# A change to a kernel

A Trainium2 kernel in Tile. Each change is traced through the code before it is run; then its result is given, and at the end why.

## The inputs

The reference program's inputs, by name, type and shape:

~~~text
x: float32 [8, 512, 256]
ctx_1024: float32 [8, 64, 256]
mask_BxSxS2_ik1: int32 [8, 512, 64]
L0_attn_W_q: float32 [256, 256]
L0_attn_W_k: float32 [256, 256]
L0_attn_W_v: float32 [256, 256]
L0_attn_W_o: float32 [256, 256]
L0_attn_W_down_kv: float32 [256, 64]
L0_attn_W_up_k: float32 [64, 256]
L0_attn_W_up_v: float32 [64, 256]
L0_ffn_W_exp: float32 [256, 1024]
L0_ffn_b_exp: float32 [1024]
L0_ffn_up_weights: float32 [10, 512, 2, 2]
L0_ffn_up_bias: float32 [1024]
L0_ffn_down_weights: float32 [10, 512, 2, 2]
L0_ffn_W_con: float32 [1024, 256]
L0_ffn_b_con: float32 [256]
L0_ffn_down_bias: float32 [256]
L1_attn_wq: float32 [1024, 256]
L1_attn_w_kv_down: float32 [128, 256]
L1_attn_w_k_up: float32 [1024, 128]
L1_attn_w_v_up: float32 [1024, 128]
L1_attn_wo: float32 [256, 1024]
L1_xattn_Wq1: float32 [256, 512]
L1_xattn_Wk1: float32 [256, 512]
L1_xattn_Wv1: float32 [256, 512]
L1_xattn_Wk2: float32 [256, 512]
L1_xattn_Wv2: float32 [256, 512]
L1_xattn_Wo: float32 [512, 256]
L1_xattn_bo: float32 [256]
L1_ffn_gamma: float32 [256]
L1_ffn_beta: float32 [256]
L1_ffn_router_w: float32 [8, 256]
L1_ffn_W1: float32 [8, 256, 1024]
L1_ffn_W2: float32 [8, 1024, 256]
~~~

## The kernel

This version passes the check below. Parts that the changes do not touch are left out, as marked.

~~~python
from contextlib import ExitStack, contextmanager
from functools import partial
import numpy as np
import concourse.bass as bass
import concourse.tile as tile
from concourse import mybir
from concourse._compat import with_exitstack
from concourse.masks import make_identity
F32 = mybir.dt.float32
I32 = mybir.dt.int32
AF = mybir.ActivationFunctionType
ALU = mybir.AluOpType
AX = mybir.AxisListType
PSUM = bass.MemoryType.PSUM
P = 128
S = 512
D = 256
S2 = 64
NT = S // P
KC = D // P
NEG = -1.0e30
LN_EPS = 1e-5
PE = mybir.EngineType.PE
ALL = {PE, mybir.EngineType.Activation, mybir.EngineType.DVE, mybir.EngineType.Pool}
SLOT = 2048
TILES = 2
def _pipeline(units, stages, later=None, pieces=1):
    units = list(units)
    stages = [s if isinstance(s, tuple) else (k, s) for k, s in enumerate(stages)]
    for step in range(len(units) + max(k for k, _ in stages)):
        for k, stage in stages:
            if 0 <= step - k < len(units):
                stage(*units[step - k])
        for _ in range(pieces):
            if later:
                later.pop(0)()
    while later:
        later.pop(0)()
@with_exitstack
def decoder_kernel(ctx: ExitStack, tc: tile.TileContext, a: dict, out: bass.AP):
    nc = tc.nc
    NB = a["x"].shape[0]
    NE = a["mo_w1"].shape[0]
    REGION = NB * S
    ETILES = REGION // P
    DOUBLES, SINGLES = 2 * REGION // (TILES * P), NE - 1
    EARLY = 2 * (REGION - S) // (TILES * P) - (NE - 1)
    ROW = D + NE + 1
    pe, act, dve, pool, sp = nc.tensor, nc.scalar, nc.vector, nc.gpsimd, nc.sync
    const = ctx.enter_context(tc.tile_pool(name="const", bufs=1))
    ring = ctx.enter_context(tc.tile_pool(name="ring", bufs=8))
    work = ctx.enter_context(tc.tile_pool(name="work", bufs=2))
    pp = {}
    @contextmanager
    def psum(name, s, t, o):
        pool_of = partial(tc.tile_pool, space=PSUM, reuse_waits="tile")
        with (
            pool_of(name=f"ps_s{name}", bufs=s) as pp["s"],
            pool_of(name=f"ps_t{name}", bufs=t) as pp["t"],
            pool_of(name=f"ps_o{name}", bufs=o) as pp["o"],
        ):
            pp["one"] = o == 1
            yield
    def phase(name):
        return tc.tile_pool(name=name, bufs=2, side="right", reuse_waits="tile")
    def slot(name):
        return ring.tile([P, SLOT], F32, tag="slot", name=name)
    def s_tile(name):
        return pp["s"].tile([P, 2, 512], F32, tag="s", name=name)
    def t_tile(name):
        return pp["t"].tile([P, 4, P], F32, tag="t", name=name)
    def o_tile(name):
        return pp["o"].tile([P, 512], F32, tag="o", name=name)
    def u_tile(name):
        return t_tile(name).rearrange("p i n -> p (i n)") if pp["one"] else o_tile(name)
    n_evac = [0]
    def evac(dst, src):
        n_evac[0] += 1
        if n_evac[0] % 2:
            dve.tensor_copy(dst, src)
        else:
            act.copy(dst, src)
    ident = const.tile([P, P], F32, name="ident")
    make_identity(nc, ident)
    mhalf = const.tile([P, NT], F32, name="mhalf")
    pool.memset(mhalf, -0.5)
    one = const.tile([1, 1], F32, name="one")
    pool.memset(one, 1.0)
    row16 = const.tile([P, 4], F32, name="row16")
# ... lines 90 to 93 left out
    aug = const.tile([P, 1], F32, name="aug")
    dve.tensor_reduce(aug, row16, AX.X, ALU.add)
    noaug = const.tile([P, 1], F32, name="noaug")
    dve.tensor_scalar(noaug, aug, -1.0, 1.0, ALU.mult, ALU.add)
    xs = [const.tile([P, NT, D], F32, name=f"x{b}") for b in range(NB)]
    def load_x(b):
        sp.dma_start(out=xs[b], in_=a["x"][b].rearrange("(i p) d -> p i d", p=P))
    load_x(0)
    def rows(w):
        return w.rearrange("(c p) n -> p c n", p=P)
# ... lines 104 to 113 left out
    wo0 = const.tile([P, KC, D], F32, name="wo0")
# ... lines 115 to 130 left out
    wup = slot("wup").rearrange("p (c n) -> p c n", c=KC)
# ... lines 132 to 134 left out
    upb = const.tile([P, 8], F32, name="upb")
    sp.dma_start(out=upb, in_=a["ff_upb"].rearrange("(c p) -> p c", p=P))
    dnb = const.tile([P, D], F32, name="dnb")
    dnb2 = work.tile([P, D], F32, tag="r", name="dnb2", bufs=1)
# ... lines 139 to 141 left out
    bo1 = const.tile([P, D], F32, name="bo1")
    sp.dma_start(out=bo1, in_=a["xa_bo"].partition_broadcast(P))
    ctxT = const.tile([P, KC, NB * S2], F32, name="ctxT")
    sp.dma_start(out=ctxT, in_=rows(a["ctxT"]))
    small = const.tile([P, 16], F32, name="small")
    sp.dma_start(out=small, in_=a["small"])
    hmask, rev = small[:, 0:8], small[:, 8:16]
    def transposed(dst, src, width=D):
        for c in range(width // P):
            t = t_tile("tT")
            for i in range(NT):
                pe.transpose(t[:, i, :], src[:, i, c * P : (c + 1) * P], ident)
            evac(dst[:, c, :], t.rearrange("p i n -> p (i n)"))
    def x_transposed(b):
        xT = work.tile([P, KC, S], F32, tag="xT", name="xT")
        transposed(xT, xs[b])
        return xT
    def normed(dst, r, on_act=False, then=None):
        st = work.tile([P, NT, 6], F32, tag="st", name="st")
        mv = work.tile([P, NT, 2], F32, tag="mv", name="mv")
        ve = work.tile([P, NT], F32, tag="ve", name="ve")
        rs = work.tile([P, NT], F32, tag="rs", name="rs")
        for i in range(NT):
            dve.bn_stats(st[:, i, :], r[:, i, :])
            dve.bn_aggr(mv[:, i, :], st[:, i, :])
        dve.tensor_scalar(ve, mv[:, :, 1], LN_EPS, None, ALU.add)
        pool.tensor_tensor(rs, ve, mhalf, ALU.pow)
        def scaling(held=lambda instruction: instruction):
            if on_act:
                dve.scalar_tensor_tensor(ve, mv[:, :, 0], -1.0, rs, ALU.mult, ALU.mult)
            for i in range(NT):
                if on_act:
                    held(
                        act.activation(dst[:, i, :], r[:, i, :], AF.Identity, bias=ve[:, i : i + 1], scale=rs[:, i : i + 1])
                    )
                    continue
                dve.tensor_scalar(
                    dst[:, i, :], r[:, i, :], mv[:, i, 0:1], rs[:, i : i + 1], ALU.subtract, ALU.mult
                )
        if then is None:
            scaling()
        else:
            then.append(scaling)
    def r_tile():
        return work.tile([P, NT, D], F32, tag="r", name="r", bufs=1)
    def project_and_norm(b, lhs, w, n, plus, later=None):
        r = r_tile()
        def piece(i2):
# ... lines 190 to 208 left out
    def p_tile(n=S, bufs=3):
        return ph.tile([P, 2, n], F32, tag="p", name="p", bufs=bufs)
    def pt_tile(bufs=2):
        return ph.tile([P, 2, NT, P], F32, tag="pt", name="pt", bufs=bufs)
    def col(name, n):
        return work.tile([P, n], F32, tag=name, name=name, bufs=4)
    def masked_softmax(s, p, m, n, scale, sums, at):
        nm = col("nm", 2)
        for j in range(2):
# ... lines 218 to 232 left out
    def probs_transposed(p, pt, n):
        for j in range(2):
            t = t_tile("tP")
            for k in range(n):
                pe.transpose(t[:, k, :], p[:, j, k * P : (k + 1) * P], ident)
            evac(pt[j], t[:, 0:n, :])
    def butterfly_ops(bfly, bias_row, ahead=4):
        def in_turn(*operands):
            tc.keep_in_program_order(pool.tensor_tensor(*operands))
        def coef(name, k, at, rows_):
            w = bfly.tile([P, 512], F32, tag="coef", name="coef", bufs=ahead + 1)
            sp.dma_start(out=w[0:rows_], in_=a[name][k, at].partition_broadcast(rows_))
            return w
        def stage(name, k, ys, cross):
# ... lines 247 to 249 left out
            for y, rows_, n in ys:
                v = y.rearrange("p c (k two s) -> p c k two s", two=2, s=stride)
                va, vb = [[v[:, c, :, j, :] for c in range(n)] for j in range(2)]
                def temp(name):
                    t = bfly.tile([P, KC, 512], F32, tag=name, name=name, bufs=1)
                    return [t[0:rows_, c].rearrange("p (k s) -> p k s", s=stride) for c in range(n)]
                def scaled_by(dst, src, w, rows_=rows_):
                    in_turn(dst, src, w[0:rows_].rearrange("p (k s) -> p k s", s=stride), ALU.mult)
# ... lines 258 to 264 left out
        def stages():
            row = bias_row.unsqueeze(1)
            for k in range(10):
                yield from stage("ff_upw", k, ((wup, P, KC), (row, 1, 1)), (1, 2))
            for k in reversed(range(10)):
                yield from stage("ff_dnw", k, ((wdnT, P, KC),), (2, 1))
        waiting, coefs, last = [], 0, None
        for fetch, run, mult in stages():
            waiting.append((fetch and fetch(), run, mult))
            coefs += fetch is not None
            while coefs == ahead:
                w, run, mult = waiting.pop(0)
                if w is not None:
                    last, coefs = w, coefs - 1
                run(*([last] if mult else []))
                yield
        for w, run, mult in waiting:
            last = w if w is not None else last
            run(*([last] if mult else []))
            yield
    live = {}
    def qk_tiles():
        q = ph.tile([P, S], F32, tag="q", name="q")
        k = ph.tile([P, S], F32, tag="k", name="k")
        return q, k
    def l0_prepare(b):
        def turn(c):
            if c == 0:
                live["xT", b] = work.tile([P, KC, S], F32, tag="xT", name="xT")
            t = t_tile("tT")
            for i in range(NT):
                pe.transpose(t[:, i, :], xs[b][:, i, c * P : (c + 1) * P], ident)
            act.copy(live["xT", b][:, c, :], t.rearrange("p i n -> p (i n)"))
        def latent():
            xT = live["xT", b]
            latT = work.tile([P, S], F32, tag="lat", name="lat")
            o = t_tile("o_lat").rearrange("p i n -> p (i n)")
            for k in range(KC):
                pe.matmul(o[0:64, :], lhsT=wlat[:, k, :], rhs=xT[:, k, :], start=(k == 0), stop=(k == KC - 1))
            act.copy(latT[0:64, :], o[0:64, :])
            live["lat", b] = latT
# ... lines 306 to 322 left out
    def l0_project(b, g):
        xT, latT = live["xT", b], live["lat", b]
        q, k = qk_tiles()
        s = s_tile("s_qk")
        for c in range(KC):
            pe.matmul(s[:, 0, :], lhsT=wq0[:, c, g * P : (g + 1) * P], rhs=xT[:, c, :], start=(c == 0), stop=(c == KC - 1))
        pe.matmul(s[:, 1, :], lhsT=wupk[:, g * P : (g + 1) * P], rhs=latT[0:64, :], start=True, stop=True)
        act.copy(q, s[:, 0, :])
        act.activation(k, s[:, 1, :], AF.Identity, bias=aug)
        live["qk", b, g] = q, k
        live["mx", b, g] = col("mx", 16).rearrange("p (i j) -> p i j", i=NT)
        live["diag", b, g] = diags[g % 2]
# ... lines 335 to 367 left out
    def l0_shift(b, g):
# ... lines 369 to 377 left out
        made = []
        for name, x, tab in (("kr", k, rise), ("kf", k, fall), ("qf", q, fall), ("qr", q, rise)):
            t = ph.tile([P, S], F32, tag=name, name=name)
# ... lines 381 to 383 left out
    def l0_probs(b, g, kt):
# ... lines 385 to 398 left out
        for s in s2:
            pt = ph.tile([P, 2, S], F32, tag="pt", name="pt", bufs=3)
# ... lines 401 to 403 left out
    def l0_values(b, g, kt):
# ... lines 405 to 417 left out
        if kt == NT - 1:
            oT = ph.tile([P, S], F32, tag="oT", name="oT", bufs=1)
# ... lines 420 to 422 left out
    def l0_finish(b, g):
        if g == 0:
            live["att", b] = work.tile([P, NT, D], F32, tag="att", name="att")
        oT, att = live.pop(("oT", b, g)), live["att", b]
# ... lines 427 to 432 left out
        dve.tensor_tensor(
            att[:, :, g * 64 : (g + 1) * 64].rearrange("p i (h n) -> p i h n", h=4),
            t[:, :, :, 0:16],
            rsum.unsqueeze(3).to_broadcast([P, NT, 4, 16]),
            ALU.mult,
        )
    def l0_output(b):
        made = {}
        def turn(c):
            if c == 0:
                if b == NB - 1:
                    made["aT"] = work.tile([P, KC, S], F32, tag="xT", name="aT")
                else:
                    made["aT"] = ph.tile([P, KC, S], F32, tag="aT", name="aT", bufs=1)
            aT = made["aT"]
            t = t_tile("tT")
            for i in range(NT):
                pe.transpose(t[:, i, :], live["att", b][:, i, c * P : (c + 1) * P], ident)
            act.copy(aT[:, c, :], t.rearrange("p i n -> p (i n)"))
        def product(i2):
            if i2 == 0:
                made["r"] = r_tile()
            aT, r = made["aT"], made["r"]
            o = t_tile("o_out").rearrange("p (j i) n -> p j (i n)", j=2)
            for j in range(2):
                i = 2 * i2 + j
                for c in range(KC):
                    pe.matmul(
                        o[:, j, :], lhsT=aT[:, c, i * P : (i + 1) * P], rhs=wo0[:, c, :], start=(c == 0), stop=(c == KC - 1)
                    )
            dve.tensor_tensor(r[:, 2 * i2 : 2 * i2 + 2, :], o, xs[b][:, 2 * i2 : 2 * i2 + 2, :], ALU.add)
            if i2 == 1:
                normed(xs[b], r, on_act=True, then=None if b == NB - 1 else scalings)
        return [partial(turn, 0), partial(turn, 1), partial(product, 0), partial(product, 1)]
    with tc.tile_pool(name="bfly", bufs=1, side="right") as bfly, phase("l0_self") as ph, psum("a", 3, 1, 1):
        vaug = [ph.tile([P, NT, 288], F32, name=f"vaug{n}", bufs=1) for n in range(2)]
        mneg = ph.tile([P, NT, P], F32, name="mneg", bufs=1)
        pool.memset(mneg, 0.0)
        for n in range(2):
            pool.memset(vaug[n], 1.0)
        scored = slot("scored").rearrange("p (h n) -> p h n", h=4)
        diags = [slot(f"diag{i}").rearrange("p (i h n) -> p i h n", i=NT, h=4) for i in range(2)]
        bias_row = bfly.tile([1, 1024], F32, name="bias_row")
        sp.dma_start(out=bias_row, in_=a["ff_bexp"].rearrange("(o n) -> o n", o=1))
        butterfly = butterfly_ops(bfly, bias_row)
        units = [(b, g) for b in range(NB) for g in range(4)]
        later, scalings = [], []
        with tc.manual_schedule(engines={PE}):
            turn0, turn1, latent, values = l0_prepare(0)
            turn0()
            turn1()
            dve.tensor_tensor(wkT, wkT, wvT, ALU.add)
            o = o_tile("o_wlat")
            for c in range(KC):
                for k in range(KC):
# ... lines 488 to 493 left out
                    )
            act.copy(wlat.rearrange("p c n -> p (c n)"), o[:, 0 : KC * 64])
            latent()
            l0_project(*units[0])
# ... lines 498 to 539 left out
        for piece in later:
            piece()
        for scaling in scalings:
            scaling()
        unfinished = l0_output(NB - 1)
        for _ in butterfly:
            pass
        o = o_tile("o_bias")
        for f in range(8):
            pe.matmul(o[:, f : f + 1], lhsT=bias_row[0:1, f * P : (f + 1) * P], rhs=one, start=True, stop=True)
        dve.tensor_tensor(upb, o[:, 0:8], upb, ALU.add)
    ctx.enter_context(psum("b", 2, 3, 1))
    wqT = slot("wqT").rearrange("p (c n) -> p c n", c=KC)
# ... lines 553 to 559 left out
    def weights_of_layer_1():
        sp.dma_start(out=wqT, in_=rows(a["at_wqT"]))
        sp.dma_start(out=wkdT, in_=rows(a["at_wkdT"]))
        sp.dma_start(out=wkuT, in_=a["at_wkuT"])
        sp.dma_start(out=wvuT, in_=a["at_wvuT"])
        sp.dma_start(out=cs[:, 0, :], in_=a["rope"][0])
        for h in range(0, P, 32):
            sp.dma_start(out=cs[h : h + 32, 1, :], in_=a["rope"][1][h ^ 32 : (h ^ 32) + 32, :])
        sp.dma_start(out=causal, in_=a["causal"])
    def nothing(*_):
        pass
    def turned_x(b):
        xT = work.tile([P, KC, S], F32, tag="xT", name="xT")
        for c in range(KC):
            t = t_tile("tT")
            for i in range(NT):
                pe.transpose(t[:, i, :], xs[b][:, i, c * P : (c + 1) * P], ident)
            act.copy(xT[:, c, :], t.rearrange("p i n -> p (i n)"))
        return xT
    def l0x_keys(b):
        bd = ph.tile([P, KC, 8, S2], F32, tag="bd", name="bd")
        for c in range(KC):
            pool.tensor_tensor(
                bd[:, c],
                ctxT[:, c, b * S2 : (b + 1) * S2].unsqueeze(1).to_broadcast([P, 8, S2]),
                hmask.unsqueeze(2).to_broadcast([P, 8, S2]),
                ALU.mult,
            )
        mi = ph.tile([P, NT, S2], I32, tag="mi", name="mi")
        sp.dma_start(out=mi, in_=a["mask"][b].rearrange("(i p) k -> p i k", p=P))
        bias = ph.tile([P, NT, S2], F32, tag="bias", name="bias")
        dve.tensor_scalar(bias, mi, 1.0, 4.0e9, ALU.subtract, ALU.mult)
        live["bd", b], live["bias", b] = bd, bias
    def l0x_scores(b, i):
        xT, bd, bias = live["xT", b], live["bd", b], live["bias", b]
        if i == 0:
            live["sums", b] = ph.tile([P, NT, 16], F32, tag="sums", name="sums")
        ss = [s_tile("s_xs") for _ in range(2)]
        for c in range(KC):
            for r in range(4):
                quarter = slice(32 * r, 32 * r + 32)
                pe.matmul(
                    ss[r // 2][:, r % 2, c * P : (c + 1) * P],
                    lhsT=xT[quarter, c, i * P : (i + 1) * P],
                    rhs=bd[quarter, c, 2 * r : 2 * r + 2].rearrange("p h k -> p (h k)"),
                    start=True,
                    stop=True,
                )
        p = ph.tile([P, 16, S2], F32, tag="p", name="p")
        mx = col("mx16", 16)
        for j, s in enumerate(ss):
            dve.tensor_tensor(
                p[:, 8 * j : 8 * j + 8].rearrange("p (r h) k -> p r h k", r=2),
                s[:, :, 0 : 2 * P].rearrange("p r (h k) -> p r h k", k=S2),
                bias[:, i, :].unsqueeze(1).unsqueeze(1).to_broadcast([P, 2, 4, S2]),
                ALU.add,
            )
        dve.tensor_reduce(mx, p, AX.X, ALU.max)
        pool.tensor_tensor(p, p, mx.unsqueeze(2).to_broadcast([P, 16, S2]), ALU.subtract)
        live["p", b, i] = p
    def l0x_exps(b, i):
        act.activation(live["p", b, i], live["p", b, i], AF.Exp, scale=0.25)
    def l0x_sums(b, i):
        dve.tensor_reduce(live["sums", b][:, i, :], live["p", b, i], AX.X, ALU.add)
    def l0x_transposes(b, i):
        pf = live.pop(("p", b, i)).rearrange("p h k -> p (h k)")
        if i == 0:
            live["pt", b] = ph.tile([P, 8, S], F32, tag="pt", name="pt", bufs=1)
        pt = live["pt", b]
        for c in range(2):
            t = t_tile("tP")
            for h in range(4):
                pe.transpose(t[:, h, :], pf[:, (4 * c + h) * P : (4 * c + h + 1) * P], ident)
            act.copy(pt[:, 4 * c : 4 * c + 4, i * P : (i + 1) * P], t)
    def l0x_values(b):
        pt = live.pop(("pt", b))
        s = s_tile("s_xpv")
        for c in range(KC):
            for r in range(4):
                pe.matmul(
                    s[32 * r : 32 * r + 32, c, :],
                    lhsT=v2[b % 2][:, 4 * c + r, :],
                    rhs=pt[:, 2 * r + c, :],
                    start=True,
                    stop=True,
                )
        oT = ph.tile([P, KC, S], F32, tag="oT", name="oT", bufs=1)
        for c in range(KC):
            act.copy(oT[:, c, :], s[:, c, :])
        live["oT", b] = oT
        if b + 2 < NB:
            l0x_context(b + 2)
    def l0x_context(b):
        for j in range(2):
            sp.dma_start(
                out=v2[b % 2][64 * j : 64 * (j + 1), :, 16 * j : 16 * (j + 1)],
                in_=a["ctx"][b * S2 : (b + 1) * S2, :].rearrange("k (h two n) -> k h two n", two=2, n=16)[:, :, j, :],
            )
    def l0x_back(b):
        oT, sums = live.pop(("oT", b)), live.pop(("sums", b))
        rsum = ph.tile([P, NT, 16], F32, tag="rsum16", name="rsum16")
        for i in range(NT):
            dve.reciprocal(
                rsum[:, i, :].rearrange("p (c r e) -> p c r e", c=KC, r=4),
                sums[:, i, :].rearrange("p (r c e) -> p c r e", c=KC, r=4),
            )
        rx = ph.tile([P, NT, D], F32, tag="rx", name="rx", bufs=1)
        for i2 in range(2):
            t = t_tile("tO")
            for j in range(2):
                i = 2 * i2 + j
                for c in range(KC):
                    pe.transpose(t[:, 2 * j + c, :], oT[:, c, i * P : (i + 1) * P], ident)
            two = slice(2 * i2, 2 * i2 + 2)
            dve.tensor_tensor(
                rx[:, two, :].rearrange("p i (h n) -> p (i h) n", n=16),
                t.rearrange("p i (h n) -> p (i h) n", n=16),
                rsum[:, two, :].rearrange("p i h -> p (i h)").unsqueeze(2).to_broadcast([P, 32, 16]),
                ALU.mult,
            )
            pool.tensor_tensor(rx[:, two, :], rx[:, two, :], xs[b][:, two, :], ALU.add)
        normed(xs[b], rx, on_act=True, then=backs)
    ups, downs, backs, ends = [], [], [], []
    def ffn(b):
        xT = turned_x(b)
        gs = gates[b % 2]
        made = {}
        xb = work.tile([P, NT, D], F32, tag="att", name="xb")
        pool.tensor_tensor(xb, xs[b], dnb.unsqueeze(1).to_broadcast([P, NT, D]), ALU.add)
        def up(f2):
            s = s_tile("s_h")
            for j in range(2):
                f = 2 * f2 + j
                for c in range(KC):
                    pe.matmul(
                        s[:, j, :],
                        lhsT=wup[:, c, f * P : (f + 1) * P],
                        rhs=xT[:, c, :],
                        start=(c == 0),
                        stop=(c == KC - 1),
                    )
            for j in range(2):
                f = 2 * f2 + j
                act.activation(gs[f], s[:, j, :], AF.Gelu, bias=upb[:, f : f + 1])
        def down(n):
            if n == 0:
                made["r"] = r_tile()
            r = made["r"]
            i, half = n // 2, n % 2
            i2, j = i // 2, i % 2
            if j == 0 and half == 0:
                made["o"] = (t_tile("o_out").rearrange("p i n -> p (i n)") if i2 else o_tile("o_out")).rearrange(
                    "p (i n) -> p i n", i=2
                )
            for f in range(4 * half, 4 * half + 4):
                pe.matmul(
                    made["o"][:, j, :],
                    lhsT=gs[f][:, i * P : (i + 1) * P],
                    rhs=wdn[:, f, :],
                    start=(f == 0),
                    stop=(f == 7),
                )
            if j == 0 or half == 0:
                return
            two = slice(2 * i2, 2 * i2 + 2)
            dve.tensor_tensor(r[:, two, :], made["o"], xb[:, two, :], ALU.add)
            if i2 == 1:
                normed(xs[b], r, on_act=True, then=ends)
        ups.extend(partial(up, f2) for f2 in range(4))
        waiting.append([partial(down, n) for n in range(2 * NT)])
    waiting = []
    with phase("l0_context_ffn") as ph, tc.manual_schedule(engines=ALL):
        v2 = [ph.tile([P, 8, 32], F32, name=f"v2{n}", bufs=1) for n in range(2)]
        for n in range(2):
            pool.memset(v2[n], 0.0)
            l0x_context(n)
        l0x_keys(0)
        live["xT", 0] = turned_x(0)
        more = [slot(f"gate{n}") for n in range(2)]
        few = ph.tile([P, 8, S], F32, name="few", bufs=1)
        gates = [
            [few[:, f, :] for f in range(8)],
            [more[f // 4][:, f % 4 * S : (f % 4 + 1) * S] for f in range(8)],
        ]
        weights_of_layer_1()
        wdn = ph.tile([P, 8, D], F32, tag="wdn", name="wdn", bufs=1)
        def wdn_piece(f):
            t = t_tile("tW")
            for j in range(4):
                pe.transpose(t[:, j, :], wdnT[:, j % 2, (f + j // 2) * P : (f + j // 2 + 1) * P], ident)
            act.copy(wdn[:, f : f + 2, :].rearrange("p f n -> p (f n)"), t.rearrange("p j n -> p (j n)"))
        steps_ = [(b, i) for b in range(NB) for i in range(NT)]
        early = unfinished + [partial(wdn_piece, f) for f in range(0, 8, 2)]
        def one(queue):
            if queue:
                queue.pop(0)()
            elif early:
                early.pop(0)()
        def scale(queue):
            if queue:
                queue.pop(0)()
        for n in range(len(steps_) + 3):
            b, i = n // NT, n % NT
            first = n == NT
            if n < len(steps_):
                l0x_scores(b, i)
            if 0 < n <= len(steps_):
                l0x_sums(*steps_[n - 1])
            if i == 3 and waiting and (len(waiting) > 1 or not ups):
                downs.extend(waiting.pop(0))
            one(downs)
            if 0 < n <= len(steps_):
                l0x_transposes(*steps_[n - 1])
            if i == 1 and b > 1:
                l0x_back(b - 1)
            one(ups)
            if i == 2 and b > 1 or n == NT + 1:
                scale(backs)
            if i == 3:
                scale(ends)
            if n < len(steps_):
                l0x_exps(b, i)
            if i == 0 and b:
                l0x_values(b - 1)
            if first:
                l0x_back(0)
            if i == 2 and b + 1 < NB:
                live["xT", b + 1] = turned_x(b + 1)
            if downs:
                downs.pop(0)()
            if i == 0 and b + 1 < NB:
                l0x_keys(b + 1)
            if i == 2 and b > 1 or n == NT + 1:
                ffn(b - 1)
        while ups or downs or waiting:
            if ups:
                ups.pop(0)()
            if not downs and waiting and (len(waiting) > 1 or not ups):
                downs.extend(waiting.pop(0))
            for _ in range(2):
                if downs:
                    downs.pop(0)()
            scale(ends)
        scale(ends)
    turned = slot("turned").rearrange("p (two j n) -> p two j n", two=2, j=2)
    woT1 = slot("woT1").rearrange("p (c n) -> p c n", c=8)
    sp.dma_start(out=woT1, in_=rows(a["at_woT"]))
    def big_tile(name, bufs=1):
        return ph.tile([P, 8, S], F32, tag="big", name=name, bufs=bufs)
    dram = ctx.enter_context(tc.tile_pool(name="dram", bufs=1, space=bass.MemoryType.DRAM))
    rows_in = dram.tile([NE * REGION, ROW], F32, name="rows_in")
    total = dram.tile([NB * S + P, D], F32, name="total")
    keep = ctx.enter_context(tc.tile_pool(name="routing", bufs=1))
    inumbers = keep.tile([P, NB * NT + NE], I32, name="inumbers")
    numbers = keep.tile([P, NB * NT + NE], F32, name="numbers")
    tokens_at = keep.tile([P, NB * NT + 1], F32, name="tokens_at")
    pool.iota(inumbers[:, 0 : NB * NT + 1], pattern=[[P, NB * NT + 1]], base=0, channel_multiplier=1)
    dve.tensor_copy(tokens_at, inumbers[:, 0 : NB * NT + 1])
    zero = keep.tile([P, ROW], F32, name="zero")
    pool.memset(zero, 0.0)
    dve.tensor_copy(zero[:, D + NE : D + NE + 1], tokens_at[:, NB * NT : NB * NT + 1])
    fills = rows_in.rearrange("(n r p) d -> n p r d", p=P, r=NT)
    for n in range(NE * REGION // (NT * P)):
        sp.dma_start(out=fills[n], in_=zero.unsqueeze(1).to_broadcast([P, NT, ROW]))
    def l1_prepare(b, c):
        cols = slice(c * P, (c + 1) * P)
        def turn():
            live["xT", b] = x_transposed(b)
        def latent():
            xT = live["xT", b]
            latT = work.tile([P, S], F32, tag="lat", name="lat")
            o = u_tile("o_lat")
            for k in range(KC):
                pe.matmul(o, lhsT=wkdT[:, k, :], rhs=xT[:, k, :], start=(k == 0), stop=(k == KC - 1))
            evac(latT, o)
            live["lat", b] = latT
        def q_and_k():
# ... lines 837 to 841 left out
            qk = ph.tile([P, 2, S], F32, tag="qk", name="qk", bufs=3)
# ... lines 843 to 849 left out
        def v():
            latT = live["lat", b]
            t = t_tile("t_v")
            for j in range(NT):
                pe.matmul(t[:, j, :], lhsT=latT[:, j * P : (j + 1) * P], rhs=wvuT[:, cols], start=True, stop=True)
            v = ph.tile([P, NT, P], F32, tag="vc", name="vc", bufs=3)
            act.copy(v, t)
            qk = live.pop(("qk", b, c))
            live["qkv", b, c] = qk[:, 0, :], qk[:, 1, :], v
# ... lines 859 to 861 left out
    GROUPS = ((0, 1), (2,), (3,))
    def scaled(p, sums, n):
        rsum = col("rsum", 4)
        dve.reciprocal(rsum[:, 0:2], sums[:, 0:2])
        for j in range(2):
            dve.tensor_scalar(p[:, j, 0:n], p[:, j, 0:n], rsum[:, j : j + 1], None, ALU.mult)
    put_off = []
    def l1_scores(b, c, m):
        q, k, _ = live["qkv", b, c]
        s = s_tile("s_sc")
        width = sum(i + 1 for i in GROUPS[m]) * P
        p = ph.tile([P, 2, width], F32, tag=f"p{m}", name="p")
        sums = col("sums", 4)
        at = 0
# ... lines 876 to 887 left out
        at = 0
# ... lines 889 to 896 left out
    def l1_blocks(m):
        ats = [sum(j + 1 for j in GROUPS[m] if j < i) for i in GROUPS[m]]
        return [
            [(i, at + k) for i, at in zip(GROUPS[m], ats) if k <= i] for k in range(GROUPS[m][-1] + 1)
        ]
    def l1_transposes(b, c, m):
        p = live.pop(("p", b, c, m))
        pt = pt_tile(bufs=3)
        order = [at for block in l1_blocks(m) for _, at in block]
        for j in range(2):
            t = t_tile("tP")
            for n, at in enumerate(order):
                pe.transpose(t[:, n, :], p[:, j, at * P : (at + 1) * P], ident)
            act.copy(pt[:, j, 0 : len(order), :], t[:, 0 : len(order), :])
        live["pt", b, c, m] = pt
    def out_done(b, c, o, w, n, plus, then=None):
        if c == 0:
            live["aT", b] = big_tile("aT")
        aT = live["aT", b]
        evac(aT[:, c, :], o)
        if c == n - 1:
            project_and_norm(b, aT, w, n, plus(), put_off)
            if then:
                then(b)
    def l1_values(b, c):
        _, _, v = live.pop(("qkv", b, c))
# ... lines 923 to 938 left out
    BEHIND = (1, 2, 0)
# ... lines 940 to 942 left out
        for at in range(len(units) + 1):
# ... lines 944 to 981 left out
    HALF = (S + S2) // 2
# ... lines 983 to 995 left out
    def l1x_context_values(b):
        o = u_tile("o_v2")
        for kc in range(KC):
            pe.matmul(o, lhsT=ctxT[:, kc, b * S2 : (b + 2) * S2], rhs=wv2[:, kc, :], start=(kc == 0), stop=(kc == KC - 1))
        vx = [ph.tile([P, S], F32, tag=f"vx{n}", name="vx") for n in range(2)]
        evac(vx[0], o)
        for n in range(2):
            sp.dma_start(out=vx[1][S2 * n : S2 * (n + 1)], in_=vx[0][S2 * (1 - n) : S2 * (2 - n)])
        live["vx", b], live["vx", b + 1] = vx, vx[::-1]
    def l1x_share(b):
        live["xT", b] = x_transposed(b)
    def l1x_project(b, c, what):
        xT = live["xT", b]
        cols = slice(c * P, (c + 1) * P)
        if what == 0:
            q = ph.tile([P, S], F32, tag="q", name="q")
            live["qk", b, c] = q, ph.tile([P, S + 2 * S2], F32, tag="k", name="k")
# ... lines 1013 to 1034 left out
        v = ph.tile([P, NT, P], F32, tag="vc", name="vc", bufs=3)
        act.copy(v, t)
        live["qkv", b, c] = *live.pop(("qk", b, c)), v
    def l1x_ahead(b, c, i):
        nb, nc_ = (b, c + 1) if c < 3 else (b + 1, 0)
        if i != 1:
            if nb < NB:
                l1x_project(nb, nc_, {0: 0, 2: 1, 3: 2}[i])
        elif b + 1 < NB:
            if c == 1 and b % 2:
                l1x_context_values(b + 1)
            elif c == 2:
                l1x_share(b + 1)
    def l1x_scores(b, c, i):
        q, k, _ = live["qkv", b, c]
# ... lines 1050 to 1067 left out
    def l1x_transposes(b, c, i):
        p = live.pop(("p", b, c, i)).rearrange("p j n -> p (j n)")
        if i == 0:
            live["pt", b, c] = pts[c % 2], ph.tile([P, S], F32, tag="pt2", name="pt2")
# ... lines 1072 to 1080 left out
    def l1x_values(b, c, k):
# ... lines 1082 to 1085 left out
        _, _, v = live["qkv", b, c]
# ... lines 1087 to 1097 left out
        def plus():
            xb = work.tile([P, NT, D], F32, tag="att", name="xb")
            pool.tensor_tensor(xb, xs[b], bo1.unsqueeze(1).to_broadcast([P, NT, D]), ALU.add)
            return xb
        out_done(b, c, o, wo1, 4, plus, routed)
    gb = keep.tile([P, 2, KC], F32, name="gb")
    sp.dma_start(out=gb[:, 0, :], in_=a["mo_gamma"].rearrange("(c p) -> p c", p=P))
    sp.dma_start(out=gb[:, 1, :], in_=a["mo_beta"].rearrange("(c p) -> p c", p=P))
    rw = keep.tile([P, KC, NE], F32, name="rw")
    sp.dma_start(out=rw, in_=rows(a["mo_rwT"]))
    ones = keep.tile([P, P], F32, name="ones")
    under = keep.tile([P, P], F32, name="under")
# ... lines 1110 to 1113 left out
    steps = keep.tile([P, ETILES], F32, name="steps")
    region = keep.tile([P, NE], F32, name="region")
    count = keep.tile([P, NE], F32, name="count")
# ... lines 1117 to 1122 left out
    def e_tile(name):
        return work.tile([P, NT, NE], F32, tag=name, name=name, bufs=1)
    def e_col(name):
        return work.tile([P, NT], F32, tag=name, name=name, bufs=1)
    def over_e(c):
        return c.unsqueeze(2).to_broadcast([P, NT, NE])
    def over_i(c):
        return c.unsqueeze(1).to_broadcast([P, NT, NE])
    def route_norm(b):
        z = keep.tile([P, NT, ROW], F32, tag="zr", name="z")
        normed(z[:, :, 0:D], xs[b])
        dve.tensor_scalar(xs[b], xs[b], 2.0, None, ALU.mult)
        sp.dma_start(out=total[b * S : (b + 1) * S, :].rearrange("(i p) d -> p i d", p=P), in_=xs[b])
        live["z", b] = z
    def route_transposes(b):
        z = live["z", b]
        xnT = work.tile([P, KC, S], F32, tag="xT", name="xnT")
# ... lines 1140 to 1166 left out
        act.activation(pr, pr, AF.Exp, scale=1.0 / 1.5)
# ... lines 1168 to 1171 left out
    def greatest(pick, left):
        top, hit = e_col("top"), e_tile("hit")
        dve.tensor_reduce(top, left, AX.X, ALU.max)
        dve.tensor_tensor(hit, left, over_e(top), ALU.is_equal)
        dve.tensor_tensor(hit, hit, over_i(rev), ALU.mult)
        dve.tensor_reduce(top, hit, AX.X, ALU.max)
        dve.tensor_tensor(pick, over_i(rev), over_e(top), ALU.is_equal)
        return pick
    def route_picks(b):
# ... lines 1181 to 1185 left out
        picked = work.tile([P, NT + 1, NE], F32, tag="both", name="both", bufs=1)
        pool.memset(picked[:, NT, :], 0.0)
        both, z = picked[:, 0:NT, :], live["z", b]
# ... lines 1189 to 1192 left out
    def route_places(b):
        picks, picked = live.pop(("picks", b))
        o = u_tile("o_rank")
        tiles = picked.rearrange("p i e -> p (i e)")
# ... lines 1197 to 1205 left out
        for k in range(2):
            dve.tensor_tensor(hit, picks[k], rank, ALU.mult)
            dve.tensor_reduce(place, hit, AX.X, ALU.add)
            row = work.tile([P, NT], I32, tag=f"irow{k}", name="irow", bufs=2)
# ... lines 1210 to 1217 left out
    tables = ctx.enter_context(tc.tile_pool(name="tables", bufs=1))
    def e_vec(name):
        return tables.tile([P, NE], F32, name=name)
    def passed(dst, c, less, every, op):
        at = steps[:, 0 : ETILES : every]
        n = ETILES // every
        grid = tables.tile([P, NE, ETILES], F32, tag="grid", name="grid")[:, :, 0:n]
        dve.tensor_scalar(dst, c, -float(less), None, ALU.add)
        dve.tensor_tensor(grid, dst.unsqueeze(2).to_broadcast([P, NE, n]), at.unsqueeze(1).to_broadcast([P, NE, n]), op)
        dve.tensor_reduce(dst, grid, AX.X, ALU.add)
    def up_to(dst, n):
        t = tables.tile([P, NE, NE], F32, tag="cum", name="cum")
        dve.tensor_tensor(t, rev.unsqueeze(1).to_broadcast([P, NE, NE]), rev.unsqueeze(2).to_broadcast([P, NE, NE]), ALU.is_ge)
        dve.tensor_tensor(t, t, n.unsqueeze(1).to_broadcast([P, NE, NE]), ALU.mult)
        dve.tensor_reduce(dst, t, AX.X, ALU.add)
    def taken(dst, n, cum, limit):
        dve.tensor_tensor(dst, cum, n, ALU.subtract)
        dve.tensor_scalar(dst, dst, float(limit), None, ALU.min)
        dve.scalar_tensor_tensor(dst, cum, float(limit), dst, ALU.min, ALU.subtract)
    def look_up(e, tile_, mine, n, count_of, cum, first, size):
        spread = [P, n, NE]
        off = tables.tile([P, NE], F32, tag="off", name="off")
# ... lines 1240 to 1244 left out
        past = tables.tile([P, EARLY, NE], F32, tag="past", name="past")[:, 0:n]
# ... lines 1246 to 1254 left out
        none = tables.tile([P, EARLY], F32, tag="none", name="none")[:, 0:n]
        dve.tensor_scalar(none, e, NE - 0.5, float(NE * ETILES - TILES), ALU.is_gt, ALU.mult)
        dve.tensor_tensor(tile_, tile_, none, ALU.max)
    def whole_numbers(tab, name):
        dve.tensor_scalar(tab[:, 0, :], tab[:, 0, :], float(NE - 1), None, ALU.min)
        itab = tables.tile([1, 2, tab.shape[2]], I32, name=name)
        dve.tensor_copy(itab, tab[0:1])
        return itab
    tables_rows = ctx.enter_context(tc.tile_pool(name="rows", bufs=1))
    used = e_vec("used")
    mine1 = tables.tile([P, EARLY, NE], F32, name="mine1")
    LATE = DOUBLES - EARLY
    mine2 = tables.tile([P, LATE + SINGLES + 1, NE], F32, name="mine2")
    where = {}
    def early_blocks():
        full, cum = e_vec("full"), e_vec("cum1")
        passed(full, count, TILES * P, TILES, ALU.is_ge)
        up_to(cum, full)
        tab = tables.tile([P, 2, EARLY], F32, name="tab1")
        look_up(tab[:, 0, :], tab[:, 1, :], mine1, EARLY, full, cum, None, TILES)
        taken(used, full, cum, EARLY)
        itab = whole_numbers(tab, "itab1")
        for n in range(EARLY):
            where[n] = itab[:, :, n], mine1[:, n, :], TILES
    def late_blocks():
        tiles, pairs, cum, more = e_vec("tiles"), e_vec("pairs"), e_vec("cum2"), e_vec("more")
        n = LATE + SINGLES + 1
        tab = tables.tile([P, 2, n], F32, name="tab2")
# ... lines 1283 to 1304 left out
    def moe_load(n, into):
        at, _, size = where[n]
        cells = tables.tile([1, 2], I32, tag="cells", name="cells", bufs=8)
# ... lines 1308 to 1312 left out
        xr = into.tile([P, TILES, ROW], F32, tag="xr", name="xr")[:, 0:size]
# ... lines 1314 to 1317 left out
    def moe_pre(n):
        size = where[n][2]
        xr = live["load", n][0]
        xnT = ph.tile([P, KC, TILES * P], F32, tag="xnT", name="xnT")[:, :, 0 : size * P]
# ... lines 1322 to 1333 left out
    def moe_up(n):
        size = where[n][2]
        _, w1, _, _ = live["load", n]
        xnT = live.pop(("xnT", n))
        h = ph.tile([P, 8, TILES * P], F32, tag="h", name="h").rearrange("p f n -> p (f n)")[:, 0 : 8 * size * P]
# ... lines 1339 to 1341 left out
            s = s_tile("s_h").rearrange("p j (k n) -> p (j k) n", n=size * P)
# ... lines 1343 to 1354 left out
    def moe_down(n):
        _, mine, size = where[n]
        h = live.pop(("h", n))
        xr, _, w2, cells = live.pop(("load", n))
# ... lines 1359 to 1368 left out
        wt = ph.tile([P, TILES, NE], F32, tag="wt", name="wt", bufs=2)[:, 0:size]
        share = ph.tile([P, TILES], F32, tag="share", name="share", bufs=2)[:, 0:size]
        to = ph.tile([P, TILES], I32, tag="to", name="to", bufs=4)[:, 0:size]
# ... lines 1372 to 1376 left out
        y = ph.tile([P, TILES, D], F32, tag="y", name="y", bufs=3)
# ... lines 1378 to 1388 left out
    AHEAD = 1
    def routed(b):
        pieces = [partial(f, b) for f in (route_norm, route_transposes, route_odds, route_picks, route_places)]
        if b == NB - 1:
            last_route.extend(pieces[:1] + 2 * [nothing] + pieces[1:])
            return
        product = put_off.pop()
        put_off.extend([lambda: (product(), pieces[0]()), nothing] + pieces[1:])
        if b == NB - 2:
            put_off.append(early_blocks)
            put_off.extend(partial(moe_load, n, tables_rows) for n in range(AHEAD))
# ... lines 1400 to 1409 left out
    ph = ctx.enter_context(phase("l1_experts"))
    last_route.append(late_blocks)
    xrows = ctx.enter_context(tc.tile_pool(name="xrows", bufs=5, side="right"))
# ... lines 1413 to 1420 left out
    for b in range(NB):
        y = ph.tile([P, NT, D], F32, tag="y_out", name="y_out", bufs=4)
        normed(y, halves[b], on_act=True)
        act.dma_start(out=out[b].rearrange("(p i) d -> p i d", p=P), in_=y)
def _shape_constants():
# ... lines 1426 to 1433 left out
    rope = np.stack([np.tile(cos.T, (2, 1)), np.tile(sin.T, (2, 1))])
# ... lines 1435 to 1441 left out
def _padded_heads(w):
    w = w.reshape(w.shape[0], -1, 16)
    return np.pad(w, ((0, 0), (0, 0), (0, 16))).reshape(w.shape[0], -1)
# ... lines 1445 to 1447 left out
    def maps(w):
        return w.transpose(0, 2, 3, 1).reshape(10, 4, 512)
# ... lines 1450 to 1489 left out
def kernel(**inputs):
# ... lines 1491 to 1494 left out
    for name, v in _arrays(inputs).items():
        arrays[f"in_{name}"] = v
        args[name] = nc.dram_tensor(f"in_{name}", v.shape, mybir.dt.from_np(v.dtype), kind="ExternalInput").ap()
    out = nc.dram_tensor("out_0", arrays["in_x"].shape, F32, kind="ExternalOutput").ap()
# ... lines 1499 to 1503 left out
~~~

## The check

Each version is built for the chip and then run in the instruction-level simulator with its race detector on. The run must end, and the outputs must be finite and agree with the reference within bounds. A version can fail by a data race, a semaphore race, a deadlock, NaN or inf, wrong values, a read of memory that it has not written, or a refusal by the build. The simulator fills memory that was never written with NaN and refuses most reads of bytes that still belong to an earlier tile. Tile gives a tile its slot at its first write; tiles of one tag take their slots in the order in which the code first writes them, while other ready work may be reordered; a deadlock over slots is found when the kernel is built.

## Change 1, to the kernel above

~~~diff
--- before.py
+++ after.py
@@ -462,7 +462,7 @@
                     )
             dve.tensor_tensor(r[:, 2 * i2 : 2 * i2 + 2, :], o, xs[b][:, 2 * i2 : 2 * i2 + 2, :], ALU.add)
             if i2 == 1:
-                normed(xs[b], r, on_act=True, then=None if b == NB - 1 else scalings)
+                normed(xs[b], r, on_act=True, then=ends if b == NB - 1 else scalings)
         return [partial(turn, 0), partial(turn, 1), partial(product, 0), partial(product, 1)]
     with tc.tile_pool(name="bfly", bufs=1, side="right") as bfly, phase("l0_self") as ph, psum("a", 3, 1, 1):
         vaug = [ph.tile([P, NT, 288], F32, name=f"vaug{n}", bufs=1) for n in range(2)]
@@ -568,8 +568,9 @@
         sp.dma_start(out=causal, in_=a["causal"])
     def nothing(*_):
         pass
-    def turned_x(b):
-        xT = work.tile([P, KC, S], F32, tag="xT", name="xT")
+    def turned_x(b, xT=None):
+        if xT is None:
+            xT = work.tile([P, KC, S], F32, tag="xT", name="xT")
         for c in range(KC):
             t = t_tile("tT")
             for i in range(NT):
@@ -605,7 +606,7 @@
                     start=True,
                     stop=True,
                 )
-        p = ph.tile([P, 16, S2], F32, tag="p", name="p")
+        p = ph.tile([P, 16, S2], F32, tag="p", name="p", bufs=4)
         mx = col("mx16", 16)
         for j, s in enumerate(ss):
             dve.tensor_tensor(
@@ -677,34 +678,30 @@
                 rsum[:, two, :].rearrange("p i h -> p (i h)").unsqueeze(2).to_broadcast([P, 32, 16]),
                 ALU.mult,
             )
-            pool.tensor_tensor(rx[:, two, :], rx[:, two, :], xs[b][:, two, :], ALU.add)
+            (pool if b else dve).tensor_tensor(rx[:, two, :], rx[:, two, :], xs[b][:, two, :], ALU.add)
         normed(xs[b], rx, on_act=True, then=backs)
-    ups, downs, backs, ends = [], [], [], []
+    pieces, backs, ends, pluses = [], [], [], []
     def ffn(b):
-        xT = turned_x(b)
-        gs = gates[b % 2]
+        xT = turned_x(b, ph.tile([P, KC, S], F32, tag="xF", name="xF", bufs=1))
         made = {}
-        xb = work.tile([P, NT, D], F32, tag="att", name="xb")
-        pool.tensor_tensor(xb, xs[b], dnb.unsqueeze(1).to_broadcast([P, NT, D]), ALU.add)
-        def up(f2):
-            s = s_tile("s_h")
-            for j in range(2):
-                f = 2 * f2 + j
-                for c in range(KC):
-                    pe.matmul(
-                        s[:, j, :],
-                        lhsT=wup[:, c, f * P : (f + 1) * P],
-                        rhs=xT[:, c, :],
-                        start=(c == 0),
-                        stop=(c == KC - 1),
-                    )
-            for j in range(2):
-                f = 2 * f2 + j
-                act.activation(gs[f], s[:, j, :], AF.Gelu, bias=upb[:, f : f + 1])
+        def up(f):
+            s = o_tile("s_h") if f % 2 else t_tile("s_h").rearrange("p i n -> p (i n)")
+            for c in range(KC):
+                pe.matmul(
+                    s,
+                    lhsT=wup[:, c, f * P : (f + 1) * P],
+                    rhs=xT[:, c, :],
+                    start=(c == 0),
+                    stop=(c == KC - 1),
+                )
+            act.activation(gates[f], s, AF.Gelu, bias=upb[:, f : f + 1])
+        def plus():
+            made["xb"] = work.tile([P, NT, D], F32, tag="att", name="xb")
+            pool.tensor_tensor(made["xb"], xs[b], dnb.unsqueeze(1).to_broadcast([P, NT, D]), ALU.add)
         def down(n):
             if n == 0:
                 made["r"] = r_tile()
-            r = made["r"]
+            xb, r = made["xb"], made["r"]
             i, half = n // 2, n % 2
             i2, j = i // 2, i % 2
             if j == 0 and half == 0:
@@ -714,7 +711,7 @@
             for f in range(4 * half, 4 * half + 4):
                 pe.matmul(
                     made["o"][:, j, :],
-                    lhsT=gs[f][:, i * P : (i + 1) * P],
+                    lhsT=gates[f][:, i * P : (i + 1) * P],
                     rhs=wdn[:, f, :],
                     start=(f == 0),
                     stop=(f == 7),
@@ -725,9 +722,9 @@
             dve.tensor_tensor(r[:, two, :], made["o"], xb[:, two, :], ALU.add)
             if i2 == 1:
                 normed(xs[b], r, on_act=True, then=ends)
-        ups.extend(partial(up, f2) for f2 in range(4))
-        waiting.append([partial(down, n) for n in range(2 * NT)])
-    waiting = []
+        pluses.append(plus)
+        pieces.extend(partial(up, f) for f in range(8))
+        pieces.extend(partial(down, n) for n in range(2 * NT))
     with phase("l0_context_ffn") as ph, tc.manual_schedule(engines=ALL):
         v2 = [ph.tile([P, 8, 32], F32, name=f"v2{n}", bufs=1) for n in range(2)]
         for n in range(2):
@@ -736,11 +733,7 @@
         l0x_keys(0)
         live["xT", 0] = turned_x(0)
         more = [slot(f"gate{n}") for n in range(2)]
-        few = ph.tile([P, 8, S], F32, name="few", bufs=1)
-        gates = [
-            [few[:, f, :] for f in range(8)],
-            [more[f // 4][:, f % 4 * S : (f % 4 + 1) * S] for f in range(8)],
-        ]
+        gates = [more[f // 4][:, f % 4 * S : (f % 4 + 1) * S] for f in range(8)]
         weights_of_layer_1()
         wdn = ph.tile([P, 8, D], F32, tag="wdn", name="wdn", bufs=1)
         def wdn_piece(f):
@@ -749,58 +742,68 @@
                 pe.transpose(t[:, j, :], wdnT[:, j % 2, (f + j // 2) * P : (f + j // 2 + 1) * P], ident)
             act.copy(wdn[:, f : f + 2, :].rearrange("p f n -> p (f n)"), t.rearrange("p j n -> p (j n)"))
         steps_ = [(b, i) for b in range(NB) for i in range(NT)]
-        early = unfinished + [partial(wdn_piece, f) for f in range(0, 8, 2)]
-        def one(queue):
+        turn0, turn1, product0, product1 = unfinished
+        def some(n):
+            for _ in range(n):
+                if pieces:
+                    pieces.pop(0)()
+        def run(queue):
             if queue:
                 queue.pop(0)()
-            elif early:
-                early.pop(0)()
-        def scale(queue):
-            if queue:
-                queue.pop(0)()
-        for n in range(len(steps_) + 3):
+        for n, aside in enumerate((None, turn0, turn1, product0)):
+            l0x_scores(*steps_[n])
+            if aside is not None:
+                aside()
+            l0x_exps(*steps_[n])
+        for n in range(NT):
+            l0x_sums(*steps_[n])
+            l0x_transposes(*steps_[n])
+        l0x_keys(1)
+        live["xT", 1] = turned_x(1)
+        l0x_values(0)
+        for f in range(0, 8, 2):
+            wdn_piece(f)
+        l0x_scores(*steps_[NT])
+        l0x_back(0)
+        product1()
+        l0x_exps(*steps_[NT])
+        run(backs)
+        ffn(0)
+        run(pluses)
+        for n in range(NT + 1, len(steps_) + 3):
             b, i = n // NT, n % NT
-            first = n == NT
+            early = b == 1 or n == 2 * NT
+            if i == 2 and b > 1:
+                run(backs)
             if n < len(steps_):
                 l0x_scores(b, i)
-            if 0 < n <= len(steps_):
+            if n <= len(steps_):
                 l0x_sums(*steps_[n - 1])
-            if i == 3 and waiting and (len(waiting) > 1 or not ups):
-                downs.extend(waiting.pop(0))
-            one(downs)
-            if 0 < n <= len(steps_):
                 l0x_transposes(*steps_[n - 1])
             if i == 1 and b > 1:
                 l0x_back(b - 1)
-            one(ups)
-            if i == 2 and b > 1 or n == NT + 1:
-                scale(backs)
-            if i == 3:
-                scale(ends)
+            some(2)
+            if i == 0:
+                l0x_values(b - 1)
             if n < len(steps_):
                 l0x_exps(b, i)
-            if i == 0 and b:
-                l0x_values(b - 1)
-            if first:
-                l0x_back(0)
             if i == 2 and b + 1 < NB:
                 live["xT", b + 1] = turned_x(b + 1)
-            if downs:
-                downs.pop(0)()
+            some(1 if early else 2)
+            if i == 1:
+                run(ends)
             if i == 0 and b + 1 < NB:
                 l0x_keys(b + 1)
-            if i == 2 and b > 1 or n == NT + 1:
+            elif i == 1 and b == 1:
+                l0x_keys(b + 1)
+            if i == 3:
+                run(pluses)
+            if i == 2 and b > 1:
                 ffn(b - 1)
-        while ups or downs or waiting:
-            if ups:
-                ups.pop(0)()
-            if not downs and waiting and (len(waiting) > 1 or not ups):
-                downs.extend(waiting.pop(0))
-            for _ in range(2):
-                if downs:
-                    downs.pop(0)()
-            scale(ends)
-        scale(ends)
+        run(pluses)
+        while pieces:
+            run(pieces)
+        run(ends)
     turned = slot("turned").rearrange("p (two j n) -> p two j n", two=2, j=2)
     woT1 = slot("woT1").rearrange("p (c n) -> p c n", c=8)
     sp.dma_start(out=woT1, in_=rows(a["at_woT"]))
~~~

### Trace

1. The hunks, in order.
- `l0_output`: the last batch's scaling goes to `ends` instead of running at once; touches `xs[NB-1]`, tags `r`, `st`, `mv`, `ve`, `rs`.
- `turned_x` takes an optional destination.
- Tag `p` of this phase goes from 2 to 4 slots.
- `l0x_back`: the add for batch 0 moves to DVE.
- `ffn`: new tag `xF` (1 slot); `up(f)` takes one PSUM bank from tag `o` or `t`; `xb` (tag `att`) is made in `plus`; one set of `gates`.
- New queues `pieces` and `pluses`.
- `few` is removed; `gates` are the two ring slots.
- New prologue and loop; tags `s` (2 slots), `t` (3), `o` (1), `bd`, `mi`, `bias`, `sums` (2 each), `pt`, `oT`, `rx`, `r` (1 each), `xT`, `att` (2 each).

2. NB. The line in `_arrays` that hands on `x` is left out. The printed code uses `l0x_context(1)` and batches `b, b+1` in pairs, so NB is even; the trace takes NB = 4, and the opening steps are alike for larger NB.

3. Space and operands. Added per partition: `xF` 4096 B, two more `p` slots 8192 B. Removed: `few` 16384 B. The total shrinks. PSUM stays 4 + 3 + 1 = 8 banks. `up` writes [128, 512] fp32, one bank, `start=(c == 0)`; ACT reads it for Gelu. The DVE add on `rx` has both inputs from partition 0. All legal.

4. Prologue. Four `l0x_scores` fill four `p` slots; each is released by `l0x_sums` and `l0x_transposes` afterwards, so the fifth `p` finds a slot. `mx16` has 4 slots and each is read inside its own call. Tag `xT`: `aT` (written by `turn0`), `xT0`, then `xT1`. `aT` lives until `product1`; `xT0` is last read by `l0x_scores(0,3)`, before `turned_x(1)`, so `xT1` takes that slot. Two slots suffice.

5. Tag `r` and `ends`. `product0` makes `r`; `product1` puts the scaling on `ends`, a name defined before the call. The scaling runs at `run(ends)` in n=5. Is a second `r` written first by `down(0)` of `ffn(0)`? At n=5 only `up(0..2)` have run. `down(0)` is piece 8 and its first write to `r` is in `down(3)`, at n=8. No cycle on `r`.

6. Statistics tags, 2 slots. `l0x_back(0)` takes set A, released by `run(backs)` in the prologue; `product1` takes set B, released at n=5. Pieces per step: n=5..8 three each (pieces 0 to 11), n=9 four (12 to 15). At n=9 `l0x_back(1)` takes a set, `down(7)` takes the other, and `run(ends)` in the same step releases the latter; `run(backs)` at n=10 releases the former. Never more than two are live. `xs[NB-1]` is next read by `turned_x` at n=10 or later, after its scaling at n=5.

7. `ffn` data. `plus` for batch 0 runs straight after `ffn(0)`; for batch 1 `ffn(1)` is at n=10, `run(pluses)` at n=11, `down(0)` at n=13. `made["xb"]` exists in time. The last batch's `plus` is the `run(pluses)` after the loop. `gates` of batch 1 are written from n=11, after the last `down` of batch 0 at n=9. In `o`, `down(0..3)` holds the one slot across n=7 and n=8 with no `up` between. In `t`, `down(4..7)` falls wholly inside n=9 for batch 0; for batch 1 the pieces run n=11: 0-3, n=12: 4-7, n=13: 8-11, n=14: 12-15, with `turned_x` taking two `t` tiles beside the held one of three. That fits. The scaling from n=14 waits on `ends` until n=17, holding `r` and one statistics set; `l0x_back(3)` at n=17 takes the other set, and the next `r` write, `down(3)` of batch 2, is also at n=17 in the second `some`, before `run(ends)`.

8. Step 7 is followed up. At n=17 (i=1), `down(3)` of batch 2 writes a new `r` on DVE; the old `r` is read by the ACT scaling issued later, which needs `dve.scalar_tensor_tensor(ve, ...)`, later on DVE. Check the count: `ffn(1)` at n=10 comes after both `some`, so batch 1 is n=11..14 as listed; `run(ends)` at n=13 finds the queue empty; `down(7)` appends at n=14. `ffn(2)` at n=14 gives n=15: 0-3, n=16: 4-7, n=17: 8-11. Piece 11 is `down(3)`, in `some(2)` just before `if i == 1: run(ends)`. Its `dve.tensor_tensor(r[:, two, :], ...)` needs the single `r` slot, which is released only after a DVE instruction behind it. Under `manual_schedule(engines=ALL)`, taken as program order per engine, that is a cycle, for any NB of at least 3.

9. Keys. Calls of `l0x_keys`: (0) and (1) in the prologue; n=5 (b=1, i=1) makes keys 2; n=8 (b=2, i=0) makes keys 3. Every batch gets keys once. Is a slot free at n=5? Tag `bd` has 2 slots: keys 0 were last read by `l0x_scores(0,3)`, so keys 2 take that slot, and likewise `mi` and `bias`. At n=8 keys 3 take the slot of keys 1, last read by `l0x_scores(1,3)` at n=7. Both close.

10. `pt`, `oT`, `rx`, `sums`. `pt` of batch 1 is first written at n=5, after `l0x_values(0)`. At n=8 `l0x_transposes(1,3)` precedes `l0x_values(1)`, and the next `pt` starts at n=9. `oT` of batch 1 (n=8) follows `l0x_back(0)`. `rx` of batch 1 (n=9) follows the prologue's `run(backs)`. `sums` of batch b is read in `l0x_back(b)` before batch b+2 writes. `wdn` is complete before any `down`. These hold.

11. Does the end of n=9 hide the same fault? There the early steps of three pieces make `down(7)` land at i=1, directly before `run(ends)`, so batch 0 is clean. From batch 1 on, `down(7)` lands at i=2 and the scaling waits three steps, while the next batch reaches `down(3)` one call ahead of it. In the passing code `scale(ends)` ran at i=3, ahead of the next `r` write. Even with DVE free to reorder, no wrong value would come from here, since `xs[1]` is not read in between; `plus` for batch 2 reads `xs[2]`.

12. Weighing. Space, operands, PSUM slots, keys and statistics all close. The one fault is at n=17: `down(3)` of batch 2 needs the only `r` slot, held until the scaling of batch 1, whose DVE instruction and ACT reads come later in a manually ordered stream. The remaining doubt is whether the manual schedule binds DVE order that strictly, and the value of NB. The forecast is a deadlock over the `r` slot, found at build.

Verdict before the run: it deadlocks (chance of passing: 10 in 100).

### Result

The version deadlocked.

~~~text
DeadlockException: Deadlock detected!
Tile both_20262 (needed by I-20263, InstMemset from kernel.py::1190) is waiting for a slot of tag 'both' (without tag= or offset=, a tile's tag is its name) of pool 'work' (bufs=1); all of that tag's slots are held by both_19433.
Tile r_8104 (needed by I-8123, InstTensorTensor from kernel.py::722) is waiting for a slot of tag 'r' (without tag= or offset=, a tile's tag is its name) of pool 'work' (bufs=1); all of that tag's slots are held by r_7811.
Tile tT_8174 (needed by I-8175, InstMatmult from kernel.py::577) is waiting for a slot of tag 't' of pool 'ps_tb' (bufs=3); all of that tag's slots are held by o_out_8163, tP_8151, tP_8157.
If the tiles on a line above must be live at the same time, raise bufs= for their tag or give some of them another tag.
  line 1502, in kernel: with tile.TileContext(nc) as tc:
~~~

## Trying a fix

Step 8 found it: `r_8104`, written by I-8123 at line 722, waits for `r_7811`, whose scaling is queued behind it. The tail repeats the slip: batch NB-2's scaling is still in `ends` before `while pieces`, and one final `run(ends)` cannot serve two. Both need draining earlier.

~~~diff
--- before.py
+++ after.py
@@ -791,5 +791,5 @@
                 live["xT", b + 1] = turned_x(b + 1)
             some(1 if early else 2)
-            if i == 1:
+            if i in (1, 3):
                 run(ends)
             if i == 0 and b + 1 < NB:
@@ -802,4 +802,5 @@
                 ffn(b - 1)
         run(pluses)
+        run(ends)
         while pieces:
             run(pieces)
~~~

Batch 1's scaling, queued at n=14, now runs at n=15, before `down(3)` at n=17; later batches repeat this. The runs at n=5 and n=9 stay. After the loop, batch NB-2 is scaled before the last `down(3)`, and the final run scales batch NB-1. No slots or space are added, and statistics sets stay within two. The remaining risk is a cycle in tags `t` or `o`, or in later left-out lines, which the first deadlock hid. Chance of passing: 86 in 100.

The patched version passed the check.

The run confirms that the order builds and agrees with the reference in the simulator; the patched version was not run on a chip. The patch cures the fault: both added drains come before the next first write of `r`, and no slot is added. It gives up two steps of the deferral at i=3. By the order of the code, calling `run(ends)` before the first `some(2)` at i=1, in place of the calls at i=1 and i=3, would also clear `r` in the loop. The two hunks ran together, so neither is proven alone.

## Why change 1 failed

The rule comes from the message: a tile waits until a slot of its tag is released. With `bufs=1` on tag `r`, the deferred `scaling` of one batch has to be issued before the next batch's `down(3)`; that order comes from the code. Before the change, `scale(ends)` at i=3 protected these lines, and after the loop it stood inside the drain, once per turn.

The end of the changed code has a second defect beside the cycle. Two scalings come due there, for batches NB-2 and NB-1, and one `run(ends)` takes only the first. The last batch's would never run, so its `xs` would keep the values from before its `ffn` even if the build had gone through. The added drain serves both. No run shows this defect alone.

On a chip. The build stops while the instructions are being ordered, so no program exists and nothing reaches a chip.

The trace in hindsight. The forecast was right. Step 8 decided it, and its piece counts recompute correctly. Three statements do not stand as written. Step 2's working value of NB is a guess at left-out lines: `tP_8151` and `tP_8157` are numbered after I-8123, so `l0x_transposes` likely ran at n=18, which needs NB of at least 5, and the finding does not depend on it. Step 12's single fault at n=17 is one of several, since the same order recurs for later batches. Step 4 lists `aT` ahead of `xT0`, though `turned_x(0)` is called before `turn0`; its finding that two slots suffice holds. Step 11's remark on wrong values concerns only the late scaling, and does not reach the one `run(ends)` after the loop, which leaves the last batch's scaling undone. The result settles step 12's doubt that the manual schedule binds the DVE order. The trace did not follow the drain after the loop, where the same cycle stands; the patched version removes it.

To carry over. When a manually scheduled loop is re-timed and the last reader of a one-slot tile sits on a deferred queue, count for each batch, and for the drain after the loop, whether that queue is run before the next first write under the same tag, and whether every entry is run at all.
